# First raw-Bass version of a fused transformer layer: 16-head shared-latent causal attention, post-norm, top-half routed FFN with one-hot gather and scatter, second post-norm

A Trainium2 kernel in raw Bass, reviewed for correctness before it was run.

## The reference

~~~python
import numpy as np
import jax
import jax.numpy as jnp
def _softmax(x, axis=-1):
    return jax.nn.softmax(x, axis=axis)
def _gelu(x):
    return jax.nn.gelu(x, approximate=True)
def _silu(x):
    return jax.nn.silu(x)
def _sigmoid(x):
    return jax.nn.sigmoid(x)
def _layernorm(x, axis=-1, eps=1e-05):
    m = jnp.mean(x, axis=axis, keepdims=True)
    v = jnp.var(x, axis=axis, keepdims=True)
    return (x - m) / jnp.sqrt(v + eps)
def _scatter_add(tgt, idx, src, axis=0):
    return tgt.at[idx].add(src)
def _segment_sum(src, seg, n):
    return jax.ops.segment_sum(src, seg, n)
kernel_name = 'mk_seq_postln_d1_jaxref_r8_d5901f'
def setup_inputs(seed: int=0):
    np.random.seed(seed)
    _w = jnp.asarray
    def _L0_attn_setup():
        import jax, jax.numpy as jnp
        import numpy as np
        import math
        B, T, C = (2, 256, 256)
        NH, L = (16, 128)
        key = jax.random.key(seed)
        ks = jax.random.split(key, 7)
        s = 0.02
        return {'x': jax.random.normal(ks[0], (B, T, C), dtype=jnp.float32), 'W_lat': jax.random.normal(ks[1], (C, L), dtype=jnp.float32) * s, 'b_lat': jnp.zeros((L,), dtype=jnp.float32), 'W_d': jax.random.normal(ks[2], (C, NH * L), dtype=jnp.float32) * s, 'b_d': jnp.zeros((NH * L,), dtype=jnp.float32), 'W_proj': jax.random.normal(ks[3], (NH * L, C), dtype=jnp.float32) * s, 'b_proj': jnp.zeros((C,), dtype=jnp.float32)}
    _L0_attn_in = _L0_attn_setup()
    def _L0_ffn_setup():
        import jax, jax.numpy as jnp
        import numpy as np
        B, S, D, DFF = (4, 512, 256, 1024)
        CAPACITY_FACTOR = 0.5
        K = int(CAPACITY_FACTOR * S)
        key = jax.random.key(seed)
        ks = jax.random.split(key, 5)
        hidden_states = jax.random.normal(ks[0], (B, S, D), dtype=jnp.float32)
        router_weight = jax.random.normal(ks[1], (D,), dtype=jnp.float32) * 0.02
        router_bias = jnp.zeros((1,), dtype=jnp.float32)
        w1 = jax.random.normal(ks[2], (D, DFF), dtype=jnp.float32) * (1.0 / np.sqrt(D))
        b1 = jnp.zeros((DFF,), dtype=jnp.float32)
        w2 = jax.random.normal(ks[3], (DFF, D), dtype=jnp.float32) * (1.0 / np.sqrt(DFF))
        b2 = jnp.zeros((D,), dtype=jnp.float32)
        return {'hidden_states': hidden_states, 'router_weight': router_weight, 'router_bias': router_bias, 'w1': w1, 'b1': b1, 'w2': w2, 'b2': b2}
    _L0_ffn_in = _L0_ffn_setup()
    _d = {'L0_attn_x': _L0_attn_in['x'], 'L0_attn_W_lat': _L0_attn_in['W_lat'], 'L0_attn_b_lat': _L0_attn_in['b_lat'], 'L0_attn_W_d': _L0_attn_in['W_d'], 'L0_attn_b_d': _L0_attn_in['b_d'], 'L0_attn_W_proj': _L0_attn_in['W_proj'], 'L0_attn_b_proj': _L0_attn_in['b_proj'], 'L0_ffn_router_weight': _L0_ffn_in['router_weight'], 'L0_ffn_router_bias': _L0_ffn_in['router_bias'], 'L0_ffn_w1': _L0_ffn_in['w1'], 'L0_ffn_b1': _L0_ffn_in['b1'], 'L0_ffn_w2': _L0_ffn_in['w2'], 'L0_ffn_b2': _L0_ffn_in['b2']}
    _x0 = _d['L0_attn_x']
    _d['L0_attn_x'] = jax.random.normal(jax.random.fold_in(jax.random.key(seed), 1), (2, 512, 256), dtype=_x0.dtype)
    del _x0
    return _d
def reference(L0_attn_x, L0_attn_W_lat, L0_attn_b_lat, L0_attn_W_d, L0_attn_b_d, L0_attn_W_proj, L0_attn_b_proj, L0_ffn_router_weight, L0_ffn_router_bias, L0_ffn_w1, L0_ffn_b1, L0_ffn_w2, L0_ffn_b2):
    def _L0_attn_ref(x, W_lat, b_lat, W_d, b_d, W_proj, b_proj):
        import jax, jax.numpy as jnp
        import numpy as np
        import math
        B, T, C = (2, 256, 256)
        NH, L = (16, 128)
        Bx, Tx, Cx = x.shape
        k = x @ W_lat + b_lat
        q = (x @ W_d + b_d).reshape(Bx, Tx, NH, L)
        q = jnp.transpose(q, (0, 2, 1, 3))
        scale = 1.0 / math.sqrt(L)
        att = jnp.einsum('bhtl,bsl->bhts', q, k) * scale
        causal = jnp.tril(jnp.ones((Tx, Tx), dtype=bool))
        att = jnp.where(causal[None, None], att, -jnp.inf)
        att = jax.nn.softmax(att, axis=-1)
        y = jnp.einsum('bhts,bsl->bhtl', att, k)
        y = jnp.transpose(y, (0, 2, 1, 3)).reshape(Bx, Tx, NH * L)
        return y @ W_proj + b_proj
    def _L0_ffn_ref(hidden_states, router_weight, router_bias, w1, b1, w2, b2):
        import jax, jax.numpy as jnp
        import numpy as np
        B, S, D, DFF = (4, 512, 256, 1024)
        CAPACITY_FACTOR = 0.5
        K = int(CAPACITY_FACTOR * S)
        b, s, d = hidden_states.shape
        scores = jnp.einsum('bsd,d->bs', hidden_states, router_weight) + router_bias[0]
        top_scores, indices = jax.lax.top_k(scores, K)
        weights = jax.nn.sigmoid(top_scores)
        selected = jnp.take_along_axis(hidden_states, indices[:, :, None], axis=1)
        h = jax.nn.gelu(jnp.einsum('bkd,df->bkf', selected, w1) + b1)
        processed = jnp.einsum('bkf,fd->bkd', h, w2) + b2
        weighted = processed * weights[:, :, None]
        flat = hidden_states.reshape(b * s, d)
        flat_idx = (indices + jnp.arange(b)[:, None] * s).reshape(-1)
        out = flat.at[flat_idx].add(weighted.reshape(b * K, d))
        return out.reshape(b, s, d)
    x = L0_attn_x
    x = _layernorm(x + _L0_attn_ref(x, L0_attn_W_lat, L0_attn_b_lat, L0_attn_W_d, L0_attn_b_d, L0_attn_W_proj, L0_attn_b_proj), axis=-1)
    x = _layernorm(x + _L0_ffn_ref(x, L0_ffn_router_weight, L0_ffn_router_bias, L0_ffn_w1, L0_ffn_b1, L0_ffn_w2, L0_ffn_b2), axis=-1)
    return x
_drawn_inputs = setup_inputs
def setup_inputs(seed=0):
    import zlib
    import numpy as np
    out = dict(_drawn_inputs(seed))
    spreads = {'L0_attn_b_lat': (0.0, 0.1),
     'L0_attn_b_d': (0.0, 2.0),
     'L0_attn_b_proj': (0.0, 0.1),
     'L0_ffn_b1': (0.0, 0.596),
     'L0_ffn_b2': (0.0, 0.411)}
    factors = {'L0_attn_W_d': 6.639}
    for name, (base, spread) in spreads.items():
        noise = np.random.default_rng([zlib.crc32(name.encode()), seed]).standard_normal(out[name].shape)
        drawn = base * np.exp(spread * noise) if base else spread * noise
        out[name] = jnp.asarray(drawn.astype(out[name].dtype))
    for name, factor in factors.items():
        out[name] = (out[name] * factor).astype(out[name].dtype)
    return out
~~~

## The kernel

A first version; none has passed the check yet.

The kernel runs the whole layer on one core with hand-placed semaphores, in two blocks. The first block pipelines 32 batch-head units over scores, softmax, transposes, values and projection, and keeps near-fp32 accuracy by splitting each matmul operand into a float32r high part and a remainder. The second block normalises, ranks tokens by router score with exact tie handling, gathers the top half with one-hot matmuls and runs the tanh-GELU FFN. It then scatters back with sigmoid weights, adds the residual and normalises again.

~~~python
import math
from contextlib import ExitStack
import concourse.bass as bass
from concourse import mybir
F32 = mybir.dt.float32
F32R = mybir.dt.float32r
BF16 = mybir.dt.bfloat16
ACT = mybir.ActivationFunctionType
ALU = mybir.AluOpType
AX_X = mybir.AxisListType.X
P = 128
BATCH, SEQ, DIM = 2, 512, 256
HEADS, LAT = 16, 128
FFN = 1024
KEEP = SEQ // 2
TILES = SEQ // P
CH = DIM // P
FCH = FFN // P
RCH = KEEP // P
UNITS = BATCH * HEADS
SCALE = 1.0 / math.sqrt(LAT)
EPS = 1e-5
MASKED = -1.0e38
MIN_N = 256
P_OFF = [P * (j * (j + 1) // 2) for j in range(TILES)]
P_COLS = P * TILES * (TILES + 1) // 2
PT_OFF = {3: P, 2: 2 * P, 1: 4 * P, 0: 7 * P}
PT_COLS = 11 * P
def mk_layer_kernel(nc, x, W_lat, b_lat, W_d, b_d, W_proj, b_proj, router_w, router_b,
                    w1, b1, w2, b2, out):
    with ExitStack() as top:
        def sb(name, shape, dt=F32, stack=top):
            return stack.enter_context(nc.sbuf_tensor(name, shape, dt))
        def sem(name):
            return top.enter_context(nc.semaphore(name))
        x1 = sb("x1", [P, BATCH * TILES, DIM])
        W2_AT = CH * FFN
        wf_raw = sb("wf_raw", [P, W2_AT + FCH * DIM])
        wf_hi, wf_lo = (sb(n, [P, W2_AT + FCH * DIM], F32R) for n in ("wf_hi", "wf_lo"))
        WF_PART = (W2_AT + FCH * DIM) // UNITS
        ident = sb("ident", [P, P])
        ident_bf = sb("ident_bf", [P, P], BF16)
        mask_bf = sb("mask_bf", [P, P], BF16)
        earlier = sb("earlier", [P, (2 * TILES - 1) * P], BF16)
        iota_row = sb("iota_row", [P, KEEP])
        iota_col = sb("iota_col", [P, RCH])
        bias_rows = sb("bias_rows", [HEADS + 1 + FCH, P])
        bias_cols = sb("bias_cols", [P, HEADS + 1 + FCH])
        bproj_all = sb("bproj_all", [P, DIM])
        b2_all = sb("b2_all", [P, DIM])
        rw_all = sb("rw_all", [P, DIM])
        rb_all = sb("rb_all", [P, 1])
        minus_half = sb("minus_half", [P, TILES])
        negmax = sb("negmax", [P, 2, TILES])
        sums = sb("sums", [P, 2, TILES])
        rinv = sb("rinv", [P, 2, TILES])
        B_LAT = HEADS
        B_ONE = HEADS + 1
        bank = [top.enter_context(nc.psum_tensor(f"bank{i}", [P, 512], F32)) for i in range(6)]
        ps_s3, ps_s2, ps_s10, ps_t0, ps_t1, ps_qy = bank
        ps_out = top.enter_context(nc.psum_tensor("ps_out", [P, TILES, DIM], F32))
        x_in = [sem(f"x_in{b}") for b in range(BATCH)]
        wlat_in, bias_in, wp_in, w1_in, w2_in = (sem(n) for n in ("wlat_in", "bias_in", "wp_in", "w1_in", "w2_in"))
        wd_in = [sem("wd_in0"), sem("wd_in1")]
        rows_in = sem("rows_in")
        consts0, consts = sem("consts0"), sem("consts")
        prep_pe, prep_act, prep_dve, prep_pool = (sem(n) for n in ("prep_pe", "prep_act", "prep_dve", "prep_pool"))
        wd_hi_done, wd_split = sem("wd_hi_done"), sem("wd_split")
        wp_hi_done, wp_split = sem("wp_hi_done"), sem("wp_split")
        wf_hi_done, wf_split = sem("wf_hi_done"), sem("wf_split")
        q_ready, q_hi_done, q_lo_done = sem("q_ready"), sem("q_hi_done"), sem("q_lo_done")
        scores_ready, negmax_done, exp_done, rinv_done = (
            sem(n) for n in ("scores_ready", "negmax_done", "exp_done", "rinv_done"))
        norm_act, norm_dve, norm_pool = sem("norm_act"), sem("norm_dve"), sem("norm_pool")
        pt_ready, pt_hi_done, pt_lo_done = sem("pt_ready"), sem("pt_hi_done"), sem("pt_lo_done")
        y_ready, y_hi_done, y_lo_done = sem("y_ready"), sem("y_hi_done"), sem("y_lo_done")
        proj_done, out_taken = sem("proj_done"), sem("out_taken")
        stored = [sem(f"stored{b}") for b in range(BATCH)]
        def wait(eng, s, value):
            if not isinstance(value, int) or value > 0:
                eng.wait_ge(s, value)
        att = ExitStack()
        x_nat = sb("x_nat", [P, BATCH * TILES, DIM], F32, att)
        wlat_raw = sb("wlat_raw", [P, CH, LAT], F32, att)
        wlat_hi, wlat_lo = sb("wlat_hi", [P, CH, LAT], F32R, att), sb("wlat_lo", [P, CH, LAT], F32R, att)
        wd_raw = sb("wd_raw", [P, CH, HEADS * LAT], F32, att)
        wp_raw = sb("wp_raw", [P, HEADS * DIM], F32, att)
        xT_hi = [sb(f"xT_hi{b}", [P, CH, SEQ], F32R, att) for b in range(BATCH)]
        xT_lo = [sb(f"xT_lo{b}", [P, CH, SEQ], F32R, att) for b in range(BATCH)]
        kT = [sb(f"kT{b}", [P, SEQ], F32, att) for b in range(BATCH)]
        kT_hi = [sb(f"kT_hi{b}", [P, SEQ], F32R, att) for b in range(BATCH)]
        kT_lo = [sb(f"kT_lo{b}", [P, SEQ], F32R, att) for b in range(BATCH)]
        k_hi = [sb(f"k_hi{b}", [P, TILES, LAT], F32R, att) for b in range(BATCH)]
        k_lo = [sb(f"k_lo{b}", [P, TILES, LAT], F32R, att) for b in range(BATCH)]
        wd_hi = [sb(f"wd_hi{s}", [P, CH, LAT], F32R, att) for s in range(2)]
        wd_lo = [sb(f"wd_lo{s}", [P, CH, LAT], F32R, att) for s in range(2)]
        wp_hi = [sb(f"wp_hi{s}", [P, DIM], F32R, att) for s in range(2)]
        wp_lo = [sb(f"wp_lo{s}", [P, DIM], F32R, att) for s in range(2)]
        qT_hi, qT_lo = sb("qT_hi", [P, SEQ], F32R, att), sb("qT_lo", [P, SEQ], F32R, att)
        yT_hi, yT_lo = sb("yT_hi", [P, SEQ], F32R, att), sb("yT_lo", [P, SEQ], F32R, att)
        probs = [sb(f"probs{s}", [P, P_COLS], F32, att) for s in range(2)]
        pT_hi, pT_lo = sb("pT_hi", [P, PT_COLS], F32R, att), sb("pT_lo", [P, PT_COLS], F32R, att)
        def p_tile(s, j):
            return probs[s][:, P_OFF[j]:P_OFF[j] + (j + 1) * P]
        score_bank = {3: ps_s3[:, :], 2: ps_s2[:, 0:384], 1: ps_s10[:, MIN_N:2 * MIN_N], 0: ps_s10[:, 0:P]}
        turns = [([0], ps_t0, slice(PT_OFF[0], PT_OFF[0] + 4 * P)),
                 ([1], ps_t1, slice(PT_OFF[1], PT_OFF[1] + 3 * P)),
                 ([3, 2], ps_t0, slice(PT_OFF[3], PT_OFF[3] + 3 * P))]
        STAGES = (2, 1, 0, -1, -2)
        LOOP = 0
        def periods(eng, body):
            def at(p, fixed):
                body(p, fixed % 2, {k: (fixed + k) // HEADS for k in STAGES},
                     {k: 0 <= fixed + k < UNITS for k in STAGES})
            def loop(first):
                with eng.Fori(0, LOOP) as i:
                    for k in range(2):
                        at(i * 2 + (first + k), first + k)
            if not LOOP:
                for p in range(-1, UNITS + 2):
                    at(p, p)
                return
            for p in range(-1, 2):
                at(p, p)
            loop(2)
            for p in range(2 + 2 * LOOP, HEADS + 2):
                at(p, p)
            loop(HEADS + 2)
            for p in range(HEADS + 2 + 2 * LOOP, UNITS + 2):
                at(p, p)
        def head_of(p, k, batch):
            return p + (k - batch[k] * HEADS)
        def cols(ap, head, width):
            return ap[:, bass.ds(head * width, width)]
        with att, nc.Block() as block:
            @block.sync
            def _(sp):
                sp.dma_start(x_nat[:, 0:TILES, :], x[0].rearrange("(j p) d -> p j d", p=P)).then_inc(x_in[0], 16)
                sp.dma_start(wlat_raw[:], W_lat.rearrange("(c p) l -> p c l", p=P)).then_inc(wlat_in, 16)
                sp.dma_start(bias_rows[0:HEADS, :], b_d.rearrange("(h l) -> h l", l=LAT)).then_inc(bias_in, 16)
                sp.dma_start(bias_rows[B_LAT:B_LAT + 1, :], b_lat.rearrange("(a l) -> a l", a=1)).then_inc(bias_in, 16)
                sp.dma_start(bias_rows[B_ONE:B_ONE + FCH, :], b1.rearrange("(f l) -> f l", l=P)).then_inc(bias_in, 16)
                wd = W_d.rearrange("(c p) n -> p c n", p=P)
                sp.dma_start(wd_raw[:, :, 0:4 * LAT], wd[:, :, 0:4 * LAT]).then_inc(wd_in[0], 16)
                sp.dma_start(x_nat[:, TILES:2 * TILES, :], x[1].rearrange("(j p) d -> p j d", p=P)).then_inc(x_in[1], 16)
                sp.dma_start(wd_raw[:, :, 4 * LAT:], wd[:, :, 4 * LAT:]).then_inc(wd_in[1], 16)
                sp.dma_start(wp_raw[:].rearrange("l (h d) -> l h d", d=DIM), W_proj.rearrange("(h l) d -> l h d", l=LAT)).then_inc(wp_in, 16)
                for dst, src in ((bproj_all, b_proj), (b2_all, b2), (rw_all, router_w), (rb_all, router_b)):
                    n = src.shape[0]
                    sp.dma_start(dst[:], src.rearrange("(a n) -> a n", a=1).broadcast_to([P, n])).then_inc(rows_in, 16)
                sp.dma_start(wf_raw[:, 0:W2_AT].rearrange("p (c f) -> p c f", c=CH),
                             w1.rearrange("(c p) f -> p c f", p=P)).then_inc(w1_in, 16)
                sp.dma_start(wf_raw[:, W2_AT:].rearrange("p (f d) -> p f d", f=FCH),
                             w2.rearrange("(f p) d -> p f d", p=P)).then_inc(w2_in, 16)
            @block.tensor
            def _(pe):
                def product(dst, left, right, first=True, last=True, check=False):
                    (lh, ll), (rh, rl) = left, right
                    pe.matmul(dst, lh, rh, start=first, stop=False, skip_group_check=check)
                    pe.matmul(dst, lh, rl, start=False, stop=False, skip_group_check=check)
                    return pe.matmul(dst, ll, rh, start=False, stop=last, skip_group_check=check)
                pe.wait_ge(consts, 1)
                pe.wait_ge(bias_in, 48)
                n = HEADS + 1 + FCH
                pe.transpose(ps_out[:, 0, 0:n], bias_rows[:, :], ident[0:n, 0:n]).then_inc(prep_pe, 1)
                for b in range(BATCH):
                    pe.wait_ge(x_in[b], 16)
                    for c in range(CH):
                        dst = (ps_t0, ps_t1)[c]
                        if b:
                            pe.wait_ge(prep_dve, 7)
                        for j in range(TILES):
                            last = pe.transpose(dst[:, j * P:(j + 1) * P],
                                                x_nat[:, b * TILES + j, c * P:(c + 1) * P], ident[:, :])
                        last.then_inc(prep_pe, 1)
                    pe.wait_ge(prep_pool, 1)
                    for c in range(CH):
                        pe.wait_ge(prep_dve, 6 * b + 2 + c)
                        last = product(ps_qy[:, :], (wlat_hi[:, c, :], wlat_lo[:, c, :]),
                                       (xT_hi[b][:, c, :], xT_lo[b][:, c, :]), c == 0, c == CH - 1)
                    last.then_inc(prep_pe, 1)
                    pe.wait_ge(prep_dve, 6 * b + 4)
                    for j in range(TILES):
                        last = pe.transpose(ps_t0[:, j * P:(j + 1) * P], kT[b][:, j * P:(j + 1) * P], ident[:, :])
                    last.then_inc(prep_pe, 1)
                pe.wait_ge(consts, 5)
                pe.wait_ge(prep_dve, 13)
                def scores(p, batch):
                    b = batch[0]
                    for j in (3, 2, 1, 0):
                        n = max((j + 1) * P, MIN_N)
                        dst = {3: ps_s3[:, :], 2: ps_s2[:, 0:384], 1: ps_s10[:, MIN_N:], 0: ps_s10[:, 0:MIN_N]}[j]
                        if j == 3:
                            wait(pe, q_lo_done, p + 1)
                        if j:
                            wait(pe, exp_done, p * 4 - {3: 3, 2: 2, 1: 0}[j])
                        t = slice(j * P, (j + 1) * P)
                        product(dst, (qT_hi[:, t], qT_lo[:, t]), (kT_hi[b][:, 0:n], kT_lo[b][:, 0:n]), last=False)
                        last = pe.matmul(dst[:, t], ident_bf[:, :], mask_bf[:, :], start=False, stop=True)
                        if j != 1:
                            last.then_inc(scores_ready, 1)
                def turn(p, place, n):
                    tiles, dst, _ = turns[n]
                    s = (place + 1) % 2
                    if n == 0:
                        wait(pe, norm_act, p)
                        wait(pe, norm_dve, p)
                        wait(pe, norm_pool, p * 2)
                    wait(pe, pt_lo_done, p * 3 - (3, 4, 2)[n])
                    at = 0
                    for i in tiles:
                        for j in range(i, TILES):
                            last = pe.transpose(dst[:, at:at + P], p_tile(s, j)[:, i * P:(i + 1) * P], ident[:, :])
                            at += P
                    last.then_inc(pt_ready, 1)
                def queries(p, place, batch):
                    b, s = batch[1], (place + 1) % 2
                    wait(pe, wd_split, p + 2)
                    wait(pe, y_lo_done, p - 1)
                    for c in range(CH):
                        last = product(ps_qy[:, :], (wd_hi[s][:, c, :], wd_lo[s][:, c, :]),
                                       (xT_hi[b][:, c, :], xT_lo[b][:, c, :]), c == 0, c == CH - 1)
                    last.then_inc(q_ready, 1)
                def values(p, batch, live):
                    b = batch[-1]
                    wait(pe, pt_lo_done, p * 3)
                    wait(pe, q_lo_done, p + 2 if live else UNITS)
                    for i in range(TILES):
                        n = max((TILES - i) * P, MIN_N)
                        a = PT_OFF[i] + (TILES - i) * P - n
                        last = product(ps_qy[:, SEQ - n:], (k_hi[b][:, i, :], k_lo[b][:, i, :]),
                                       (pT_hi[:, a:a + n], pT_lo[:, a:a + n]), i == 0, i == TILES - 1)
                    last.then_inc(y_ready, 1)
                def project(p, place, batch):
                    b, s = batch[-2], place % 2
                    first, final = False, False
                    if isinstance(p, int):
                        first, final = p - 2 == b * HEADS, p - 2 == (b + 1) * HEADS - 1
                    wait(pe, wp_split, p - 1)
                    wait(pe, y_lo_done, p - 1)
                    if first and b:
                        pe.wait_ge(out_taken, b)
                    for j in range(TILES):
                        t = slice(j * P, (j + 1) * P)
                        last = product(ps_out[:, j, :], (yT_hi[:, t], yT_lo[:, t]), (wp_hi[s][:, :], wp_lo[s][:, :]),
                                       first and j % 2 == 0, final, True)
                    last.then_inc(proj_done, 1)
                def period(p, place, batch, live):
                    if live[0]:
                        scores(p, batch)
                    if live[-1]:
                        turn(p, place, 0)
                        turn(p, place, 1)
                    if live[1]:
                        queries(p, place, batch)
                    if live[-1]:
                        turn(p, place, 2)
                    if live[-2]:
                        project(p, place, batch)
                    if live[-1]:
                        values(p, batch, live[1])
                periods(pe, period)
            @block.scalar
            def _(act):
                for b in range(BATCH):
                    for c in range(CH):
                        act.wait_ge(prep_pe, 4 * b + 2 + c)
                        act.copy(xT_hi[b][:, c, :], (ps_t0, ps_t1)[c][:, :]).then_inc(prep_act, 1)
                    act.wait_ge(prep_dve, 6 * b + 4)
                    act.mul(kT_hi[b][:, :], kT[b][:, :], SCALE).then_inc(prep_act, 1)
                    act.wait_ge(prep_pe, 4 * b + 5)
                    act.copy(k_hi[b][:, :, :], ps_t0[:, :].rearrange("p (j l) -> p j l", l=LAT)).then_inc(prep_act, 1)
                def exps(p, place, js):
                    for j in js:
                        wait(act, negmax_done, p * 4 + (4 - j if j > 1 else 4))
                        act.activation(p_tile(place, j), score_bank[j], ACT.Exp, bias=negmax[:, place, j:j + 1],
                                       scale=1.0, accum_out=sums[:, place, j:j + 1]).then_inc(exp_done, 1)
                def turned(p, n):
                    wait(act, pt_ready, p * 3 - 2 + n)
                    dst = turns[n][2]
                    act.copy(pT_hi[:, dst], turns[n][1][:, 0:dst.stop - dst.start]).then_inc(pt_hi_done, 1)
                def period(p, place, batch, live):
                    if live[-2]:
                        wait(act, y_ready, p - 1)
                        wait(act, proj_done, p - 2)
                        act.copy(yT_hi[:, :], ps_qy[:, :]).then_inc(y_hi_done, 1)
                    if live[0]:
                        wait(act, pt_ready, p * 3 - 3)
                        exps(p, place, (3, 2))
                    if live[-1]:
                        wait(act, y_ready, p - 1)
                        turned(p, 0)
                    if live[0]:
                        exps(p, place, (1, 0))
                    if live[-1]:
                        turned(p, 1)
                    if live[1]:
                        wait(act, q_ready, p + 2)
                        wait(act, scores_ready, p * 3 + 3)
                        h = head_of(p, 1, batch)
                        act.activation(qT_hi[:, :], ps_qy[:, :], ACT.Identity,
                                       bias=cols(bias_cols, h, 1), scale=1.0).then_inc(q_hi_done, 1)
                    if live[-1]:
                        turned(p, 2)
                    if live[0]:
                        wait(act, rinv_done, p + 1)
                        act.mul(p_tile(place, 3), p_tile(place, 3), rinv[:, place, 3:4]).then_inc(norm_act, 1)
                act.wait_ge(prep_dve, 1)
                periods(act, period)
            @block.vector
            def _(dve):
                dve.wait_ge(prep_pe, 1)
                dve.tensor_copy(bias_cols[:, :], ps_out[:, 0, 0:HEADS + 1 + FCH]).then_inc(prep_dve, 1)
                for b in range(BATCH):
                    for c in range(CH):
                        dve.wait_ge(prep_act, 4 * b + 1 + c)
                        dve.tensor_tensor(xT_lo[b][:, c, :], (ps_t0, ps_t1)[c][:, :],
                                          xT_hi[b][:, c, :].bitcast(F32), ALU.subtract).then_inc(prep_dve, 1)
                    dve.wait_ge(prep_pe, 4 * b + 4)
                    dve.wait_ge(prep_dve, 1)
                    dve.tensor_scalar(kT[b][:, :], ps_qy[:, :], bias_cols[:, B_LAT:B_LAT + 1], None,
                                      ALU.add).then_inc(prep_dve, 1)
                    dve.wait_ge(prep_act, 4 * b + 3)
                    dve.wait_ge(prep_dve, 6 * b + 4)
                    dve.scalar_tensor_tensor(kT_lo[b][:, :], kT[b][:, :], SCALE, kT_hi[b][:, :].bitcast(F32),
                                             ALU.mult, ALU.subtract).then_inc(prep_dve, 1)
                    dve.wait_ge(rows_in, 64)
                    dve.wait_ge(x_in[b], 16)
                    dve.tensor_tensor(x1[:, b * TILES:(b + 1) * TILES, :], x_nat[:, b * TILES:(b + 1) * TILES, :],
                                      bproj_all[:, :].unsqueeze(1).broadcast_to([P, TILES, DIM]),
                                      ALU.add).then_inc(prep_dve, 1)
                    dve.wait_ge(prep_act, 4 * b + 4)
                    dve.tensor_tensor(k_lo[b][:, :, :], ps_t0[:, :].rearrange("p (j l) -> p j l", l=LAT),
                                      k_hi[b][:, :, :].bitcast(F32), ALU.subtract).then_inc(prep_dve, 1)
                def maxima(p, place, js):
                    for j in js:
                        if j:
                            wait(dve, scores_ready, p * 3 + {3: 1, 2: 2, 1: 3}[j])
                        dve.tensor_reduce(negmax[:, place, j:j + 1], score_bank[j], AX_X, ALU.max,
                                          negate=True).then_inc(negmax_done, 1)
                def turned(p, n):
                    wait(dve, pt_hi_done, p * 3 - 2 + n)
                    dst = turns[n][2]
                    dve.tensor_tensor(pT_lo[:, dst], turns[n][1][:, 0:dst.stop - dst.start],
                                      pT_hi[:, dst].bitcast(F32), ALU.subtract).then_inc(pt_lo_done, 1)
                def period(p, place, batch, live):
                    if live[-2]:
                        wait(dve, y_hi_done, p - 1)
                        dve.tensor_tensor(yT_lo[:, :], ps_qy[:, :], yT_hi[:, :].bitcast(F32),
                                          ALU.subtract).then_inc(y_lo_done, 1)
                    if live[0]:
                        maxima(p, place, (3, 2))
                    if live[-1]:
                        turned(p, 0)
                    if live[0]:
                        maxima(p, place, (1, 0))
                    if live[-1]:
                        turned(p, 1)
                    if live[1]:
                        wait(dve, q_hi_done, p + 2)
                        h = head_of(p, 1, batch)
                        dve.scalar_tensor_tensor(qT_lo[:, :], ps_qy[:, :], cols(bias_cols, h, 1),
                                                 qT_hi[:, :].bitcast(F32), ALU.add, ALU.subtract).then_inc(q_lo_done, 1)
                    if live[-1]:
                        turned(p, 2)
                    if live[0]:
                        wait(dve, exp_done, p * 4 + 4)
                        dve.reciprocal(rinv[:, place, :], sums[:, place, :]).then_inc(rinv_done, 1)
                        wait(dve, rinv_done, p + 1)
                        dve.tensor_scalar(p_tile(place, 2), p_tile(place, 2), rinv[:, place, 2:3], None,
                                          ALU.mult).then_inc(norm_dve, 1)
                    if live[-2] and isinstance(p, int) and (p - 1) % HEADS == 0:
                        b = batch[-2]
                        dve.wait_ge(proj_done, (b + 1) * HEADS)
                        r = x1[:, b * TILES:(b + 1) * TILES, :]
                        dve.tensor_tensor(r, ps_out[:, :, :], r, ALU.add).then_inc(out_taken, 1)
                periods(dve, period)
            @block.gpsimd
            def _(pool):
                pool.memset(ident[:, :], 0.0).then_inc(consts0, 1)
                pool.memset(mask_bf[:, :], 0.0).then_inc(consts0, 1)
                pool.memset(earlier[:, :], 1.0).then_inc(consts0, 1)
                pool.wait_ge(consts0, 1)
                pool.affine_select(out=ident[:, :], in_=ident[:, :], compare_op=ALU.not_equal, fill=1.0, base=0,
                                   pattern=[[-1, P]], channel_multiplier=1).then_inc(consts, 1)
                pool.wait_ge(consts0, 3)
                pool.affine_select(out=mask_bf[:, :], in_=mask_bf[:, :], compare_op=ALU.is_ge, fill=MASKED, base=0,
                                   pattern=[[-1, P]], channel_multiplier=1).then_inc(consts, 1)
                pool.wait_ge(consts, 1)
                pool.tensor_copy(ident_bf[:, :], ident[:, :]).then_inc(consts, 1)
                pool.memset(pT_hi[:, 0:P].bitcast(F32), 0.0).then_inc(consts, 1)
                pool.memset(pT_lo[:, 0:P].bitcast(F32), 0.0).then_inc(consts, 1)
                pool.wait_ge(wlat_in, 16)
                pool.tensor_copy(wlat_hi[:], wlat_raw[:]).then_inc(consts0, 1)
                pool.wait_ge(consts0, 4)
                pool.tensor_tensor(wlat_lo[:], wlat_raw[:], wlat_hi[:].bitcast(F32), ALU.subtract).then_inc(prep_pool, 1)
                def split(hi, lo, src, hi_done, split_done, number):
                    pool.tensor_copy(hi, src).then_inc(hi_done, 1)
                    wait(pool, hi_done, number + 1)
                    pool.tensor_tensor(lo, src, hi.bitcast(F32), ALU.subtract).then_inc(split_done, 1)
                def split_wd(unit, place, batch):
                    wait(pool, q_ready, unit - 1)
                    split(wd_hi[place][:], wd_lo[place][:], wd_raw[:, :, bass.ds((unit - batch * HEADS) * LAT, LAT)],
                          wd_hi_done, wd_split, unit)
                def period(p, place, batch, live):
                    if live[2]:
                        split_wd(p + 2, place, batch[2])
                    if live[-1]:
                        unit, s = p - 1, (place + 1) % 2
                        wait(pool, proj_done, unit - 1)
                        split(wp_hi[s][:], wp_lo[s][:], wp_raw[:, bass.ds((unit - batch[-1] * HEADS) * DIM, DIM)],
                              wp_hi_done, wp_split, unit)
                    if live[0]:
                        wait(pool, rinv_done, p + 1)
                        for j in (1, 0):
                            last = pool.tensor_scalar(p_tile(place, j), p_tile(place, j), rinv[:, place, j:j + 1], None,
                                                      ALU.mult)
                            last.then_inc(norm_pool, 1)
                        part = bass.ds(p * WF_PART, WF_PART)
                        split(wf_hi[:, part], wf_lo[:, part], wf_raw[:, part], wf_hi_done, wf_split, p)
                pool.wait_ge(wd_in[0], 16)
                split_wd(0, 0, 0)
                pool.wait_ge(wp_in, 16)
                pool.wait_ge(wd_in[1], 16)
                pool.wait_ge(w1_in, 16)
                pool.wait_ge(w2_in, 16)
                periods(pool, period)
                pool.wait_ge(consts0, 3)
                pool.affine_select(out=earlier[:, :], in_=earlier[:, :], compare_op=ALU.is_gt, fill=0.0,
                                   base=(TILES - 1) * P, pattern=[[-1, (2 * TILES - 1) * P]],
                                   channel_multiplier=1).then_inc(consts, 1)
                pool.iota(iota_row[:, :], pattern=[[1, KEEP]], base=0, channel_multiplier=0,
                          allow_small_or_imprecise_dtypes=True).then_inc(consts, 1)
                pool.iota(iota_col[:, :], pattern=[[P, RCH]], base=0, channel_multiplier=1,
                          allow_small_or_imprecise_dtypes=True).then_inc(consts, 1)
                pool.memset(minus_half[:, :], -0.5).then_inc(consts, 1)
        CONSTS = 9
        def sems(name):
            return [sem(f"{name}{b}") for b in range(BATCH)]
        stats_done, aggr_done, var_done, rstd_done, ln_done = (
            sems(n) for n in ("stats_done", "aggr_done", "var_done", "rstd_done", "ln_done"))
        dots_done, score_done, spread_done, row_ready = (
            sems(n) for n in ("dots_done", "score_done", "spread_done", "row_ready"))
        counted, rank_done, sel_done, selT_done = (sems(n) for n in ("counted", "rank_done", "sel_done", "selT_done"))
        exp_neg, weight_half, weight_done = (sems(n) for n in ("exp_neg", "weight_half", "weight_done"))
        x1_hi_done, x1_split, gathered, xs_hi_done, xs_split = (
            sems(n) for n in ("x1_hi_done", "x1_split", "gathered", "xs_hi_done", "xs_split"))
        hidden_ready, gelu_done, h_hi_done, h_split = (
            sem(n) for n in ("hidden_ready", "gelu_done", "h_hi_done", "h_split"))
        net_ready, net_done, net_hi_done, net_split, scattered, sum_done = (
            sems(n) for n in ("net_ready", "net_done", "net_hi_done", "net_split", "scattered", "sum_done"))
        with ExitStack() as tail, nc.Block() as block:
            st = sb("st", [P, BATCH * 2, TILES, 6], F32, tail)
            mv = sb("mv", [P, BATCH * 2, TILES, 2], F32, tail)
            ve = sb("ve", [P, BATCH * 2, TILES], F32, tail)
            rstd = sb("rstd", [P, BATCH * 2, TILES], F32, tail)
            dots = sb("dots", [P, BATCH, TILES], F32, tail)
            score = sb("score", [P, BATCH, TILES], F32, tail)
            above = sb("above", [P, BATCH, TILES], F32, tail)
            same = sb("same", [P, BATCH, TILES], F32, tail)
            rank = sb("rank", [P, BATCH, TILES], F32, tail)
            e_neg = sb("e_neg", [P, BATCH, TILES], F32, tail)
            e_one = sb("e_one", [P, BATCH, TILES], F32, tail)
            weight = sb("weight", [P, BATCH, TILES], F32, tail)
            spread = sb("spread", [P, BATCH * 2, TILES, P], F32, tail)
            junk = sb("junk", [P, SEQ], F32, tail)
            junk2 = sb("junk2", [P, DIM], F32, tail)
            x1_hi = sb("x1_hi", [P, BATCH * TILES, DIM], F32R, tail)
            x1_lo = sb("x1_lo", [P, BATCH * TILES, DIM], F32R, tail)
            sel = sb("sel", [P, BATCH * TILES, KEEP], F32R, tail)
            selT = sb("selT", [P, BATCH, RCH, SEQ], F32R, tail)
            xs_hi = sb("xs_hi", [P, CH, BATCH * KEEP], F32R, tail)
            xs_lo = sb("xs_lo", [P, CH, BATCH * KEEP], F32R, tail)
            hid = sb("hid", [P, FCH, BATCH * KEEP], F32, tail)
            hid_hi = sb("hid_hi", [P, FCH, BATCH * KEEP], F32R, tail)
            hid_lo = sb("hid_lo", [P, FCH, BATCH * KEEP], F32R, tail)
            net = sb("net", [P, BATCH, RCH, DIM], F32, tail)
            net_hi = sb("net_hi", [P, BATCH, RCH, DIM], F32R, tail)
            net_lo = sb("net_lo", [P, BATCH, RCH, DIM], F32R, tail)
            ps_gather = [ps_s3, ps_s2]
            ps_hidden = [ps_s10, ps_qy, ps_s3, ps_s2]
            ps_scatter = [[ps_t0, ps_t1], [ps_s10, ps_qy]]
            def x1_of(b):
                return x1[:, b * TILES:(b + 1) * TILES, :]
            def chosen(b):
                return slice(b * KEEP, (b + 1) * KEEP)
            @block.vector
            def _(dve):
                def layernorm(b, which):
                    k, n = which * BATCH + b, which * TILES
                    for j in range(TILES):
                        dve.bn_stats(st[:, k, j, :], x1[:, b * TILES + j, :]).then_inc(stats_done[b], 1)
                    for j in range(TILES):
                        dve.wait_ge(stats_done[b], n + j + 1)
                        dve.bn_aggr(mv[:, k, j, :], st[:, k, j, :]).then_inc(aggr_done[b], 1)
                    dve.wait_ge(aggr_done[b], n + TILES)
                    dve.tensor_scalar(ve[:, k, :], mv[:, k, :, 1], EPS, None, ALU.add).then_inc(var_done[b], 1)
                    dve.wait_ge(rstd_done[b], which + 1)
                    for j in range(TILES):
                        r = x1[:, b * TILES + j, :]
                        dve.tensor_scalar(r, r, mv[:, k, j, 0:1], rstd[:, k, j:j + 1],
                                          ALU.subtract, ALU.mult).then_inc(ln_done[b], 1)
                def router_scores(b):
                    for j in range(TILES):
                        dve.wait_ge(ln_done[b], j + 1)
                        dve.scalar_tensor_tensor(junk2[:, :], x1[:, b * TILES + j, :], 1.0, rw_all[:, :], ALU.mult,
                                                 ALU.mult, accum_out=dots[:, b, j:j + 1]).then_inc(dots_done[b], 1)
                    dve.wait_ge(dots_done[b], TILES)
                    dve.tensor_scalar(score[:, b, :], dots[:, b, :], rb_all[:, 0:1], None, ALU.add).then_inc(score_done[b], 1)
                    dve.wait_ge(score_done[b], 1)
                    dve.tensor_copy(spread[:, b, :, :], score[:, b, :].unsqueeze(2).broadcast_to([P, TILES, P])
                                    ).then_inc(spread_done[b], 1)
                def ranks(b):
                    dve.wait_ge(row_ready[b], 1)
                    for j in range(TILES):
                        mine = score[:, b, j:j + 1]
                        before = earlier[:, (TILES - 1 - j) * P:(TILES - 1 - j) * P + SEQ]
                        dve.tensor_scalar(junk[:, :], ps_t0[:, :], mine, None, ALU.is_gt, ALU.add,
                                          accum_out=above[:, b, j:j + 1]).then_inc(counted[b], 1)
                        dve.wait_ge(counted[b], 2 * j + 1)
                        dve.scalar_tensor_tensor(junk[:, :], ps_t0[:, :], mine, before, ALU.is_equal, ALU.mult,
                                                 accum_out=same[:, b, j:j + 1]).then_inc(counted[b], 1)
                        dve.wait_ge(counted[b], 2 * j + 2)
                    dve.tensor_tensor(rank[:, b, :], above[:, b, :], same[:, b, :], ALU.add).then_inc(rank_done[b], 1)
                    dve.wait_ge(rank_done[b], 1)
                    dve.tensor_copy(spread[:, BATCH + b, :, :], rank[:, b, :].unsqueeze(2).broadcast_to([P, TILES, P])
                                    ).then_inc(spread_done[b], 1)
                    for j in range(TILES):
                        dve.tensor_scalar(sel[:, b * TILES + j, :], iota_row[:, :], rank[:, b, j:j + 1], None,
                                          ALU.is_equal).then_inc(sel_done[b], 1)
                    dve.wait_ge(row_ready[b], 2)
                    for q in range(RCH):
                        dve.tensor_scalar(selT[:, b, q, :], ps_t1[:, :], iota_col[:, q:q + 1], None,
                                          ALU.is_equal).then_inc(selT_done[b], 1)
                    dve.wait_ge(exp_neg[b], 1)
                    dve.tensor_scalar(e_one[:, b, :], e_neg[:, b, :], 1.0, None, ALU.add).then_inc(weight_half[b], 1)
                    dve.wait_ge(weight_half[b], 1)
                    dve.reciprocal(weight[:, b, :], e_one[:, b, :]).then_inc(weight_done[b], 1)
                dve.wait_ge(rows_in, 64)
                dve.wait_ge(consts, CONSTS)
                for b in range(BATCH):
                    dve.wait_ge(out_taken, b + 1)
                    layernorm(b, 0)
                    router_scores(b)
                    ranks(b)
                    for c in range(CH):
                        dve.wait_ge(xs_hi_done[b], c + 1)
                        dve.tensor_tensor(xs_lo[:, c, chosen(b)], ps_gather[c][:, chosen(b)],
                                          xs_hi[:, c, chosen(b)].bitcast(F32), ALU.subtract).then_inc(xs_split[b], 1)
                for f in range(FCH):
                    dve.wait_ge(gelu_done, f + 1)
                    dve.tensor_copy(hid_hi[:, f, :], hid[:, f, :]).then_inc(h_hi_done, 1)
                    dve.wait_ge(h_hi_done, f + 1)
                    dve.tensor_tensor(hid_lo[:, f, :], hid[:, f, :], hid_hi[:, f, :].bitcast(F32),
                                      ALU.subtract).then_inc(h_split, 1)
                for b in range(BATCH):
                    dve.wait_ge(net_ready[b], 1)
                    dve.tensor_tensor(net[:, b, :, :], ps_out[:, b * RCH:(b + 1) * RCH, :],
                                      b2_all[:, :].unsqueeze(1).broadcast_to([P, RCH, DIM]), ALU.add).then_inc(net_done[b], 1)
                    dve.wait_ge(net_hi_done[b], 1)
                    dve.tensor_tensor(net_lo[:, b, :, :], net[:, b, :, :], net_hi[:, b, :, :].bitcast(F32),
                                      ALU.subtract).then_inc(net_split[b], 1)
                for b in range(BATCH):
                    dve.wait_ge(weight_done[b], 1)
                    for j in range(TILES):
                        r = x1[:, b * TILES + j, :]
                        dve.wait_ge(scattered[b], j // 2 + 1)
                        dve.scalar_tensor_tensor(r, ps_scatter[b][j // 2][:, (j % 2) * DIM:(j % 2 + 1) * DIM],
                                                 weight[:, b, j:j + 1], r, ALU.mult, ALU.add).then_inc(sum_done[b], 1)
                    dve.wait_ge(sum_done[b], TILES)
                    layernorm(b, 1)
            @block.gpsimd
            def _(pool):
                for which in range(2):
                    for b in range(BATCH):
                        k = which * BATCH + b
                        pool.wait_ge(var_done[b], which + 1)
                        pool.tensor_tensor(rstd[:, k, :], ve[:, k, :], minus_half[:, :], ALU.pow).then_inc(rstd_done[b], 1)
                        if which == 0:
                            pool.wait_ge(x1_hi_done[b], 1)
                            pool.tensor_tensor(x1_lo[:, b * TILES:(b + 1) * TILES, :], x1_of(b),
                                               x1_hi[:, b * TILES:(b + 1) * TILES, :].bitcast(F32),
                                               ALU.subtract).then_inc(x1_split[b], 1)
            @block.scalar
            def _(act):
                for b in range(BATCH):
                    act.wait_ge(ln_done[b], TILES)
                    act.copy(x1_hi[:, b * TILES:(b + 1) * TILES, :], x1_of(b)).then_inc(x1_hi_done[b], 1)
                    act.wait_ge(score_done[b], 1)
                    act.activation(e_neg[:, b, :], score[:, b, :], ACT.Exp, bias=0.0, scale=-1.0).then_inc(exp_neg[b], 1)
                    act.wait_ge(gathered[b], 1)
                    for c in range(CH):
                        act.copy(xs_hi[:, c, chosen(b)], ps_gather[c][:, chosen(b)]).then_inc(xs_hi_done[b], 1)
                for f in range(FCH):
                    act.wait_ge(hidden_ready, f + 1)
                    act.activation(hid[:, f, :], ps_hidden[f % 4][:, :], ACT.Gelu_apprx_tanh,
                                   bias=bias_cols[:, B_ONE + f:B_ONE + f + 1], scale=1.0).then_inc(gelu_done, 1)
                for b in range(BATCH):
                    act.wait_ge(net_done[b], 1)
                    act.copy(net_hi[:, b, :, :], net[:, b, :, :]).then_inc(net_hi_done[b], 1)
            @block.tensor
            def _(pe):
                def product(dst, left, right, first=True, last=True, check=False):
                    (lh, ll), (rh, rl) = left, right
                    pe.matmul(dst, lh, rh, start=first, stop=False, skip_group_check=check)
                    pe.matmul(dst, lh, rl, start=False, stop=False, skip_group_check=check)
                    return pe.matmul(dst, ll, rh, start=False, stop=last, skip_group_check=check)
                for b in range(BATCH):
                    for k, dst in ((b, ps_t0), (BATCH + b, ps_t1)):
                        pe.wait_ge(spread_done[b], k // BATCH + 1)
                        for j in range(TILES):
                            last = pe.transpose(dst[:, j * P:(j + 1) * P], spread[:, k, j, :], ident[:, :])
                        last.then_inc(row_ready[b], 1)
                    pe.wait_ge(sel_done[b], TILES)
                    pe.wait_ge(x1_split[b], 1)
                    for c in range(CH):
                        for j in range(TILES):
                            t, cols_c = b * TILES + j, slice(c * P, (c + 1) * P)
                            pe.matmul(ps_gather[c][:, chosen(b)], x1_hi[:, t, cols_c], sel[:, t, :],
                                      start=(j == 0), stop=False)
                            last = pe.matmul(ps_gather[c][:, chosen(b)], x1_lo[:, t, cols_c], sel[:, t, :],
                                             start=False, stop=(j == TILES - 1))
                    last.then_inc(gathered[b], 1)
                for b in range(BATCH):
                    pe.wait_ge(xs_split[b], CH)
                pe.wait_ge(wf_split, UNITS)
                for f in range(FCH):
                    if f >= 4:
                        pe.wait_ge(gelu_done, f - 3)
                    for c in range(CH):
                        w = slice(c * FFN + f * P, c * FFN + (f + 1) * P)
                        last = product(ps_hidden[f % 4][:, :], (wf_hi[:, w], wf_lo[:, w]),
                                       (xs_hi[:, c, :], xs_lo[:, c, :]), c == 0, c == CH - 1)
                    last.then_inc(hidden_ready, 1)
                for f in range(FCH):
                    pe.wait_ge(h_split, f + 1)
                    w = slice(W2_AT + f * DIM, W2_AT + (f + 1) * DIM)
                    for r in range(BATCH * RCH):
                        t = slice(r * P, (r + 1) * P)
                        last = product(ps_out[:, r, :], (hid_hi[:, f, t], hid_lo[:, f, t]), (wf_hi[:, w], wf_lo[:, w]),
                                       f == 0 and r % RCH == 0, f == FCH - 1, True)
                        if f == FCH - 1 and r % RCH == RCH - 1:
                            last.then_inc(net_ready[r // RCH], 1)
                for b in range(BATCH):
                    pe.wait_ge(net_split[b], 1)
                    pe.wait_ge(selT_done[BATCH - 1], RCH)
                    for j in range(TILES):
                        dst = ps_scatter[b][j // 2][:, (j % 2) * DIM:(j % 2 + 1) * DIM]
                        for q in range(RCH):
                            one = selT[:, b, q, j * P:(j + 1) * P]
                            pe.matmul(dst, one, net_hi[:, b, q, :], start=(q == 0), stop=False)
                            last = pe.matmul(dst, one, net_lo[:, b, q, :], start=False, stop=(q == RCH - 1))
                        if j % 2:
                            last.then_inc(scattered[b], 1)
            @block.sync
            def _(sp):
                for b in range(BATCH):
                    sp.wait_ge(ln_done[b], 2 * TILES)
                    sp.dma_start(out[b].rearrange("(j p) d -> p j d", p=P), x1_of(b)).then_inc(stored[b], 16)
                for b in range(BATCH):
                    sp.wait_ge(stored[b], 16)
    return nc
_INS = ["L0_attn_x", "L0_attn_W_lat", "L0_attn_b_lat", "L0_attn_W_d", "L0_attn_b_d", "L0_attn_W_proj",
        "L0_attn_b_proj", "L0_ffn_router_weight", "L0_ffn_router_bias", "L0_ffn_w1", "L0_ffn_b1",
        "L0_ffn_w2", "L0_ffn_b2"]
def kernel(**inputs):
    import numpy as np
    from concourse import bacc
    from concourse.bass_utils import run_bass_kernel_spmd
    nc = bacc.Bacc("TRN2", target_bir_lowering=False, num_devices=1)
    arrays, args = {}, []
    for name in _INS:
        a = np.ascontiguousarray(inputs[name])
        arrays[f"in_{name}"] = a
        args.append(nc.dram_tensor(f"in_{name}", a.shape, mybir.dt.from_np(a.dtype), kind="ExternalInput").ap())
    out = nc.dram_tensor("out", (BATCH, SEQ, DIM), F32, kind="ExternalOutput").ap()
    mk_layer_kernel(nc, *args, out)
    r = run_bass_kernel_spmd(nc, [arrays], core_ids=[0])
    return r.results[0]["out"]
~~~

## The check

The check is the build for the chip, then a run in the instruction-level simulator with its race detector on. The run must end, and the outputs must be finite and agree with the reference within bounds. The ways it can end:

A. it passes
B. a data race: two accesses to the same memory (SBUF, PSUM or DRAM) that nothing orders, a PSUM bank conflict among them
C. a semaphore race: a wait that different increments can meet, or an increment or clear that is not ordered with a wait and can change what the wait sees
D. deadlock or hang: instructions wait on each other for ever, whether the build finds the cycle, the simulator stops, or the run times out
E. NaN or inf turns up in an output or on the way
F. wrong values: finite, but they differ from the reference by more than the check allows
G. a read of memory that was never written or still holds another tile's data, or an access out of bounds
H. the build refuses the kernel: no space, an operand or instruction that the hardware rules do not allow, or a check of the builder such as low-precision accumulation
I. the chip stops the program with an error

## The review, before the run

**Space.** Persistent SBUF tensors take about 65 KB per partition, the attention set about 119 KB and the tail set about 115 KB. The peak is about 184 KB, below the roughly 208 KiB usable. Six banks plus the two-bank `ps_out` fill PSUM exactly. About 100 semaphores are used.

**Preparation counts.** Per batch, `prep_pe` rises by 4, `prep_act` by 4 and `prep_dve` by 6, plus one each on `prep_pe` and `prep_dve` for the biases. The waits `4*b+2+c`, `6*b+4`, 7 and 13 fit. `bias_in` 48 and `rows_in` 64 wait for every DMA on their semaphore. `consts` reaches 5, then 9.

**Attention pipeline, p = -1..33.**
- Scores: `exp_done` thresholds 4p-3, 4p-2 and 4p free ps_s3, ps_s2 and ps_s10. `scores_ready` rises three times per unit, and both readers of ps_s10 wait for the third.
- Bank sharing: ACT waits for `negmax_done` 4p+4 before reading ps_s10, so it does not collide with DVE.
- Turns: `pt_lo_done` thresholds 3p-3, 3p-4 and 3p-2 match the previous users of ps_t0, ps_t1 and ps_t0.
- ps_qy alternates between queries and values under `y_lo_done` p-1 and `q_lo_done` p+2. At p=31 and 32, `project` supplies the missing `y_lo_done` wait.
- `wd_hi`, `wp_hi`, `probs`, `rinv` and `sums` are reused only after the unit two back is consumed.
- No cycle found: every wait points to an earlier period or to an earlier step of the same one. `out_taken` at p=17 precedes the first project of batch 1 at p=18.

**PSUM bits.** `first and j % 2 == 0` clears each `ps_out` bank once. The odd half then overwrites, as the Trainium skill's PSUM page allows for groups on disjoint columns. Values for i=3 read `pT[0:256]`, whose first 128 columns are memset to zero.

**Tail ordering.** Gather for batch 1 shares banks with batch 0 reads, but `sel_done[1]` follows batch 0's `xs_lo` on DVE. Hidden banks recycle under `gelu_done` f-3. Scatter banks are free after `selT_done` and `h_split`.

**Same-engine doubt.** In `router_scores`, four `scalar_tensor_tensor` calls write `junk2` with no wait on `dots_done` between them. `ranks` does wait between its `junk` writes. Only dead data is overwritten, in order on one engine, so it matters only if the detector flags same-engine write-after-write.

**Build doubts.** `pT_hi[:, 0:P].bitcast(F32)` is memset as fp32 and read as float32r. Masked score groups stop on a subset of their columns. Either could trip a builder rule, but nothing shown says so.

**Routing.** `earlier` gives t < 128j+p, so ties match `top_k`. `sel` and `selT` are consistent. Weight is 1/(1+exp(-s)), and `Gelu_apprx_tanh` matches the default JAX GELU.

**Least trusted: the second residual.** `_L0_ffn_ref` does not return only the FFN update. It returns `flat.at[flat_idx].add(weighted...)`, which already contains `hidden_states`. The caller then takes `_layernorm(x + _L0_ffn_ref(x, ...))`, so the normalised quantity is 2x + w·net.

The kernel computes `scalar_tensor_tensor(r, ps_scatter..., weight[:, b, j:j+1], r, ALU.mult, ALU.add)`, which is x + w·net. Nothing compensates: `layernorm(b, 0)` writes x1 unscaled, `net` is the W2 product plus b2, `sel` and `selT` hold ones, and `e_one` is e_neg + 1, so `weight` is the full sigmoid and not half of it.

For the 256 unselected tokens per batch, LN(2x) and LN(x) agree apart from eps. For the 256 selected tokens they do not. x has unit variance after the first norm. With b1 spread 0.596 and b2 spread 0.411, net has a standard deviation of about 0.85, and w is about 0.55. The reference therefore normalises x + 0.23·n' and the kernel x + 0.47·n', with n' of unit size. The outputs differ by roughly 0.2 RMS on half of all rows, far beyond rounding. All values stay finite.

Chances: A 3%, B 14%, C 2%, D 2%, E 1%, F 65%, G 2%, H 10%, I 1%.
Forecast: F.

## The result

The version failed with a data race.

~~~text
RaceCondition: Single-core race (core 0)
WRITE(junk2) without proper synchronization with prior op WRITE(junk2) which is DVE instruction #381, but this WRITE is only synchronized with DVE instructions through #378.
Prior Instruction I-4428 : DVE TensorScalarPtr wait:S[ln_done0]>=1 out=[dt.float32@junk2_set:[[256, 128], [1, 256]], dt.float32@dots_set:[[8, 128], [1, 1]]] in=[dt.float32@x1_set:[[2048, 128], [1, 256]], 1, dt.float32@rw_all_set:[[256, 128], [1, 256]]] op0=AluOpType.mult reverse0=False op1=AluOpType.mult reverse1=False apply_transpose=False is_tensor_scalar_addr=False is_scalar_tensor_tensor=True is_tensor_tensor_scan=False negate_second_output=False  update:S[dots_done0]++1
Current Instruction I-4430 : DVE TensorScalarPtr wait:S[ln_done0]>=2 out=[dt.float32@junk2_set:[[256, 128], [1, 256]], dt.float32@dots_set+1:[[8, 128], [1, 1]]] in=[dt.float32@x1_set+256:[[2048, 128], [1, 256]], 1, dt.float32@rw_all_set:[[256, 128], [1, 256]]] op0=AluOpType.mult reverse0=False op1=AluOpType.mult reverse1=False apply_transpose=False is_tensor_scalar_addr=False is_scalar_tensor_tensor=True is_tensor_tensor_scan=False negate_second_output=False  update:S[dots_done0]++1
  Fi
~~~

## The repair

A later version passed the same check. Against the failing version:

~~~diff
--- before.py
+++ after.py
@@ -443,6 +443,7 @@
             sems(n) for n in ("dots_done", "score_done", "spread_done", "row_ready"))
         counted, rank_done, sel_done, selT_done = (sems(n) for n in ("counted", "rank_done", "sel_done", "selT_done"))
         exp_neg, weight_half, weight_done = (sems(n) for n in ("exp_neg", "weight_half", "weight_done"))
+        x1_doubled = sems("x1_doubled")
         x1_hi_done, x1_split, gathered, xs_hi_done, xs_split = (
             sems(n) for n in ("x1_hi_done", "x1_split", "gathered", "xs_hi_done", "xs_split"))
         hidden_ready, gelu_done, h_hi_done, h_split = (
@@ -464,7 +465,7 @@
             weight = sb("weight", [P, BATCH, TILES], F32, tail)
             spread = sb("spread", [P, BATCH * 2, TILES, P], F32, tail)
             junk = sb("junk", [P, SEQ], F32, tail)
-            junk2 = sb("junk2", [P, DIM], F32, tail)
+            junk2 = sb("junk2", [P, BATCH, TILES, DIM], F32, tail)
             x1_hi = sb("x1_hi", [P, BATCH * TILES, DIM], F32R, tail)
             x1_lo = sb("x1_lo", [P, BATCH * TILES, DIM], F32R, tail)
             sel = sb("sel", [P, BATCH * TILES, KEEP], F32R, tail)
@@ -503,7 +504,7 @@
                 def router_scores(b):
                     for j in range(TILES):
                         dve.wait_ge(ln_done[b], j + 1)
-                        dve.scalar_tensor_tensor(junk2[:, :], x1[:, b * TILES + j, :], 1.0, rw_all[:, :], ALU.mult,
+                        dve.scalar_tensor_tensor(junk2[:, b, j, :], x1[:, b * TILES + j, :], 1.0, rw_all[:, :], ALU.mult,
                                                  ALU.mult, accum_out=dots[:, b, j:j + 1]).then_inc(dots_done[b], 1)
                     dve.wait_ge(dots_done[b], TILES)
                     dve.tensor_scalar(score[:, b, :], dots[:, b, :], rb_all[:, 0:1], None, ALU.add).then_inc(score_done[b], 1)
@@ -562,6 +563,7 @@
                                       ALU.subtract).then_inc(net_split[b], 1)
                 for b in range(BATCH):
                     dve.wait_ge(weight_done[b], 1)
+                    dve.wait_ge(x1_doubled[b], 1)
                     for j in range(TILES):
                         r = x1[:, b * TILES + j, :]
                         dve.wait_ge(scattered[b], j // 2 + 1)
@@ -588,6 +590,9 @@
                     act.copy(x1_hi[:, b * TILES:(b + 1) * TILES, :], x1_of(b)).then_inc(x1_hi_done[b], 1)
                     act.wait_ge(score_done[b], 1)
                     act.activation(e_neg[:, b, :], score[:, b, :], ACT.Exp, bias=0.0, scale=-1.0).then_inc(exp_neg[b], 1)
+                    act.wait_ge(x1_split[b], 1)
+                    act.wait_ge(dots_done[b], TILES)
+                    act.mul(x1_of(b), x1_of(b), 2.0).then_inc(x1_doubled[b], 1)
                     act.wait_ge(gathered[b], 1)
                     for c in range(CH):
                         act.copy(xs_hi[:, c, chosen(b)], ps_gather[c][:, chosen(b)]).then_inc(xs_hi_done[b], 1)
~~~

## Which parts matter

Each of these was run through the same check:

- the repair without its part at lines 565 to 565 (from `for j in range(TILES):`) of the failing version: passed the check
- only the part of the repair at lines 467 to 467 (from `junk2 = sb("junk2", [P, DIM], F32, tail)`) of the failing version: was refused by the build ("AssertionError: scalar_tensor_tensor free size mismatch: AP[0] has 2048 elements per partition, AP[1] has 256 elements per partition /   line 677, in kernel: mk_layer_kernel(nc, *args, out) /   line 487, in mk_layer_kernel: @block.vector")
- only the part of the repair at lines 506 to 506 (from `dve.scalar_tensor_tensor(junk2[:, :], x1[:, b * TILES + j, :], 1.0, rw`) of the failing version: was refused by the build ("IndexError: too many indices for AP: access pattern is 2-dimensional, but 4 were indexed /   line 677, in kernel: mk_layer_kernel(nc, *args, out) /   line 487, in mk_layer_kernel: @block.vector")
- the repair without its part at lines 467 to 467 (from `junk2 = sb("junk2", [P, DIM], F32, tail)`) of the failing version: was refused by the build ("IndexError: too many indices for AP: access pattern is 2-dimensional, but 4 were indexed /   line 682, in kernel: mk_layer_kernel(nc, *args, out) /   line 488, in mk_layer_kernel: @block.vector")
- the repair without its part at lines 506 to 506 (from `dve.scalar_tensor_tensor(junk2[:, :], x1[:, b * TILES + j, :], 1.0, rw`) of the failing version: was refused by the build ("AssertionError: scalar_tensor_tensor free size mismatch: AP[0] has 2048 elements per partition, AP[1] has 256 elements per partition /   line 682, in kernel: mk_layer_kernel(nc, *args, out) /   line 488, in mk_layer_kernel: @block.vector")
- the repair without its part at lines 591 to 591 (from `act.wait_ge(gathered[b], 1)`) of the failing version: deadlocked ("DeadlockException: Deadlock detected! / simulate(): machine quiescent with 7 timeline(s) still parked — deadlock: /   core 0 I-4583: parked on SemWait { wait: SyncWait { sync_type: semaphore, id: 174, ant_name: Some("x1_doubled0"), wait_mode: sem_ge_imm, wait_value: Some(1), wait_reg: None }, receive_overhead_ns: 11 }")

## Why

**The fault.** `junk2 = sb("junk2", [P, DIM], F32, tail)` is a single scratch tile. `router_scores` uses it as the main output of four `scalar_tensor_tensor` calls per batch, writing all of `junk2[:, :]` each time. The only wait inside that loop is `dve.wait_ge(ln_done[b], j + 1)`. That orders the read of `x1` after its normalisation, but says nothing of the preceding write to `junk2`. The semaphore that would say it, `dots_done[b]`, is incremented by each call but waited on only after the loop.

**How the message comes about.** Count the VectorE instructions, leaving out waits.
- Preparation gives 1 + 2·6 = 13.
- Each of the 32 units gives four maxima, one reciprocal, one normalisation, one `qT_lo`, three turns and one `yT_lo`. That is 11·32 = 352.
- `out_taken` gives 2, for a total of 367.
- `layernorm(0, 0)` gives four `bn_stats` (#368–371), four `bn_aggr` (#372–375), one `tensor_scalar` for `ve` (#376) and four normalisations (#377–380).

The `j = 0` call is therefore #381, as the tool says. The `j = 1` call waits for `S[ln_done0]>=2`, and the second increment comes from the normalisation of `j = 1`, which is #378. That is why the write is "only synchronized with DVE instructions through #378". The operands agree: `dots_set+1` and `x1_set+256` belong to `j = 1`. Program order alone between these two VectorE writes is not counted as synchronisation.

**What removes it.** Two lines work together: `junk2` becomes `[P, BATCH, TILES, DIM]`, and each call writes `junk2[:, b, j, :]`. No two calls then share bytes, so there is nothing left to order. This removes the overlap rather than hiding it. Neither line stands alone: whether one alone is applied or one alone is left out, the build refuses, with a free-size mismatch or an `IndexError`. The pair without the rest of the repair was not run.

Keeping one tile and waiting on `dots_done[b]` for `j` before each call should also order the writes (not run).

**What has nothing to do with the race.** The `x1_doubled` semaphore, the `act.mul(x1_of(b), x1_of(b), 2.0)` and its waits do not touch `junk2`. They address a second fault, readable in the code. `_L0_ffn_ref` returns `flat.at[flat_idx].add(...)`, which already holds the hidden states, and the caller adds `x` again. The target is 2x + w·net, while the failing version forms x + w·net. The doubling comes after `x1_split` and `dots_done`, so the gather operands and router dots still use undoubled values.

No run shows that second fault failing the check. Leaving out only the ScalarE part ended in deadlock, not in a value comparison. In code order, the VectorE stream places `dve.wait_ge(x1_doubled[b], 1)` after the `net` loop. The only increment of that semaphore is on the `act.mul`, in the ScalarE stream before `act.wait_ge(gathered[b], 1)`. With that part gone VectorE waits on `x1_doubled0` and nothing can increment it. This is a missing increment, not a cycle.

The check does not need the VectorE wait itself: the repair without it passed. VectorE has already waited on `xs_hi_done[b]`, whose increments come from ScalarE copies issued after the multiply. That this is the ordering the checker credits is an inference, in keeping with its "through #378" wording.

**Not settled.** The message is cut off at "Fi". What the failing version would have reported next, had only `junk2` been cured, was not run.

## On a chip

Probably only the checker objects to the `junk2` race; the missing doubling would, by the code, still give wrong values there. By the code, `junk2` is never read, and the useful result goes to separate columns of `dots` through `accum_out`, so the order of the two scratch writes cannot change an output. The Trainium skill's VectorE page measures stale same-engine read-after-write but says nothing that settles write-after-write, and no chip run is shown.

## The review in hindsight

The review found the exact place and gave it 14%, then chose F. The step that went wrong is "Only dead data is overwritten, in order on one engine, so it matters only if the detector flags same-engine write-after-write." It left that condition open and in effect assumed that program order on one engine would be accepted.

The code offered evidence on it. In `ranks`, `dve.wait_ge(counted[b], 2 * j + 1)` stands between two writes of `junk` whose accumulators, `above` and `same`, are different tensors. For those two calls the wait orders nothing except the scratch write. The review noticed this contrast and did not draw the conclusion. Elsewhere engines wait on their own semaphores too, as in `wait(dve, rinv_done, p + 1)` straight after VectorE's own `reciprocal`.

The second slip is one of order. A race is reported during simulation, here at the second router dot of batch 0, while wrong values can appear only when finished outputs are compared. With both suspected, the race comes first.

The residual argument, 2x + w·net against x + w·net, follows from the reference, and the repair adds exactly that doubling. It was a real second fault by the code, though no run shows it failing the check.

## What to carry to other kernels

In hand-synchronised code, treat scratch outputs as real writes: list every output operand, including one that exists only because an `accum_out` form demands it, and off TensorE find the wait or explicit drain that orders each write after the previous write of the same bytes. Here the race detector did not accept program order between two VectorE writes, so for each such reuse look for a semaphore wait that covers the earlier write, or use a separate slice. When two faults are suspected, ask which the check reaches first. When adding a wait on a new semaphore, make sure its increment is present too, since the run without it deadlocked.
